# A change to a kernel

A Trainium2 kernel in Tile. Each change is traced through the code before it is run; then its result is given, and at the end why.

## The inputs

From the reference program:

~~~python
kernel_name = 'mk_macaron_d2_jaxref_r8_d865b0'
~~~

The reference program's inputs, by name, type and shape:

~~~text
L0_attn_x: float32 [8, 256, 128]
L0_attn_Wq: float32 [128, 128]
L0_attn_Wk: float32 [128, 128]
L0_attn_Wv: float32 [128, 128]
L0_attn_Wo: float32 [128, 128]
L0_attn_Wbeta: float32 [16, 128]
L0_attn_rms_weight: float32 [128]
L0_ffn_gate_w: float32 [8, 128]
L0_ffn_gate_b: float32 [8]
L0_ffn_w1: float32 [8, 128, 512]
L0_ffn_b1: float32 [8, 512]
L0_ffn_w2: float32 [8, 512, 128]
L0_ffn_b2: float32 [8, 128]
L1_attn_w_qkv: float32 [128, 384]
L1_attn_w_out: float32 [128, 128]
L1_attn_b_out: float32 [128]
L1_attn_gamma: float32 [128]
L1_attn_beta: float32 [128]
L1_ffn_Wg: float32 [128, 8]
L1_ffn_W1: float32 [8, 128, 256]
L1_ffn_W2: float32 [8, 256, 128]
~~~

## The kernel

This version passes the check below. Parts that the changes do not touch are left out, as marked.

~~~python
from contextlib import ExitStack
import concourse.bass as bass
import concourse.tile as tile
from concourse.ap import dram_disjoint_views
from concourse import mybir
from concourse.masks import make_identity
from concourse._compat import with_exitstack
F32 = mybir.dt.float32
I32 = mybir.dt.int32
BF16 = mybir.dt.bfloat16
AF = mybir.ActivationFunctionType
ALU = mybir.AluOpType
AX = mybir.AxisListType
PSUM = bass.MemoryType.PSUM
DRAM = bass.MemoryType.DRAM
P = 128
B, S, D = 8, 256, 128
NH, HD = 16, 8
E = 8
SL = P // B
NT = S // SL
TB = 4
NB = NT // TB
BW = TB * P
CT = TB * SL
F0, F1 = 512, 256
CHUNKS = [(0, 3), (3, 4), (7, 4), (11, 3), (14, 2)]
BANKS = {"h": 3, "y": 2, "m": 2, "f": 1, "gates": 1}
CAP = B * S // E
SORTED = {"f0": 9, "f1": 8}
EPS = 1e-5
QSCALE = 1.0 / HD**0.5
LAGS = {"pe": 0.5, "act": 0.3, "dve": 0.2, "pool": 0.2, "sp": 2.5}
class Weave:
    def __init__(self, load, breathe):
        self.table, self.load = None, load
        self.breathe, self.run_of_rows = breathe, 0
        self.free = dict.fromkeys(("pe", "act", "dve", "pool", "sp"), 0.0)
        self.done = {}
        self.now = 0.0
        self.streams, self.at, self.nexts, self.ranks, self.rank = [], [], [], [], 0
    def also(self, engine, us, lag=0.2):
        self.free[engine] = max(self.now, self.free[engine]) + us
        return self.free[engine] + lag
    def mark(self, key, us=None):
        self.done[key] = self.now if us is None else us
    def spawn(self, stream, rank=None):
        self.ranks.append(self.rank if rank is None else rank)
        self.streams.append(stream)
        self.at.append(self.now)
        self.nexts.append(next(stream, None))
    def run(self, streams):
        for rank, s in streams:
            self.spawn(s, rank)
        streams, at, nexts = self.streams, self.at, self.nexts
        while any(n is not None for n in nexts):
            best = None
            for i, n in enumerate(nexts):
                if n is None:
                    continue
                if n[0] in self.free:
# ... lines 62 to 66 left out
                else:
                    continue
                if best is None or (start, -self.ranks[i], at[i]) < best[:3]:
                    best = start, -self.ranks[i], at[i], i
            if best is None:
                raise RuntimeError([(st.__name__, n) for st, n in zip(streams, nexts) if n])
            start, _, _, i = best
            self.rank = self.ranks[i]
            if nexts[i][0] in self.free:
                engine, us, lag, table = nexts[i] + (None, None, LAGS[nexts[i][0]], None)[len(nexts[i]) :]
                if engine == "pool":
                    if start > self.free["pool"] + 1.0:
# ... lines 79 to 95 left out
def kernel_body(ctx: ExitStack, tc: tile.TileContext, a: dict, out: bass.AP):
    nc = tc.nc
    act, dve, pe, pool = nc.scalar, nc.vector, nc.tensor, nc.gpsimd
    const = ctx.enter_context(tc.tile_pool(name="const", bufs=1))
    work = ctx.enter_context(tc.tile_pool(name="work", bufs=2))
    small = ctx.enter_context(tc.tile_pool(name="small", bufs=3))
    psum = {}
    x = const.tile([P, NT, D], F32, name="x")
    first = CHUNKS[0][1]
    nc.sync.dma_start(out=x[:, :first, :], in_=a["x"][:, :first, :])
    def load(name, cols, queue=nc.sync):
        t = const.tile([P, cols], F32, name=f"w_{name}")
        queue.dma_start(out=t, in_=a[name])
        return t
# ... lines 110 to 112 left out
    ident = const.tile([P, P], F32, name="ident")
    make_identity(nc, ident)
    ones = const.tile([P, P], F32, name="ones")
    pool.memset(ones, 1.0)
    mean_col = const.tile([P, 1], F32, name="mean_col")
    pool.memset(mean_col, 1.0 / D)
    minus_half = const.tile([P, 1], F32, name="minus_half")
    pool.memset(minus_half, -0.5)
    rev = const.tile([P, E], F32, name="rev")
    for e in range(E):
        pool.memset(rev[:, e : e + 1], float(E - e))
    earlier = const.tile([P, P], F32, name="earlier")
# ... lines 125 to 128 left out
    row = const.tile([P, 4], I32, name="row")
    pool.iota(row, pattern=[[0, 4]], base=0, channel_multiplier=1)
    col = const.tile([P, 4], I32, name="col")
    pool.iota(col, pattern=[[1, 4]], base=0, channel_multiplier=0)
    part = const.tile([P, 4], F32, name="part")
    x1 = const.tile([P, NT, D], F32, name="x1")
    pool.memset(x1[:, : (NT + E) // 2, :], 0.0)
    rows0 = load("rows0", 5 * D + NH + 1, act)
    wqT, wkT, wvT, woT, b2 = (rows0[:, i * D : (i + 1) * D] for i in range(5))
    b2 = b2[:E, :]
    wbT, rms_w = rows0[:, 5 * D : 5 * D + NH], rows0[:, 5 * D + NH :]
    rows1 = const.tile([P, 7 * D + E], F32, name="w_rows1")
    wq1, wk1, wv1, w_out, b_out, gamma, beta = (rows1[:, i * D : (i + 1) * D] for i in range(7))
    Wg = rows1[:, 7 * D :]
    def slots_of(n, k=2):
        return (k * n * P + E * (P - 1)) // P
    def bank(tag, k, shape, name):
        return psum["pool"].tile(shape, F32, tag=f"{tag}{k % BANKS[tag]}", name=name, bufs=1)
    def bc(t, n):
        return t.unsqueeze(len(t.shape)).to_broadcast([*t.shape, n])
    def bc_mid(t, n):
        return t.unsqueeze(1).to_broadcast([t.shape[0], n, t.shape[1]])
    def woven(dram, moe, pools):
        scan_room = pools.enter_context(ExitStack())
        scan = scan_room.enter_context(tc.tile_pool(name="scan", bufs=2))
        def breathe():
            pool.tensor_tensor(breath, breath, minus_half.to_broadcast([P, 2]), ALU.pow)
# ... lines 156 to 158 left out
        xd = dram.tile([B, S, D], F32, name="xd", tag="xd", bufs=1)
        n_f = F0 // P
        n_c = len(CHUNKS)
        def vec(n):
            return "dve", 0.07 + 0.00105 * n, 0.14
        tile_no = const.tile([P, slots_of(NT)], F32, name="tile_no")
# ... lines 165 to 168 left out
        before = const.tile([E, 2, E], F32, name="before")
        pool.memset(before, 1.0)
        pool.affine_select(
            out=before[:, 1, :], in_=before[:, 1, :], compare_op=ALU.is_ge, fill=0.0, base=0,
            pattern=[[1, E]], channel_multiplier=-1,
        )
        ones16, earlier16 = (const.tile([P, P], BF16, name=name) for name in ("ones16", "earlier16"))
        before16 = const.tile([E, 2, E], BF16, name="before16")
        breath = const.tile([P, 2], F32, name="breath")
        def constants():
# ... lines 179 to 181 left out
            yield vec(E)
            dve.tensor_copy(before16[:, 1, :], before[:, 1, :])
            yield vec(P)
            dve.tensor_copy(ones16, ones)
# ... lines 186 to 198 left out
        heads_of = const.tile([P, NH], F32, name="heads_of")
# ... lines 200 to 205 left out
        tiny = const.tile([P, 1], F32, name="tiny")
        pool.memset(tiny, 1e-30)
        sooner = const.tile([P, E, E], I32, name="sooner")
# ... lines 209 to 213 left out
        order = const.tile([P, 2], F32, name="order")
        for k in range(2):
            pool.memset(order[:, k : k + 1], float(k))
        centred = const.tile([P, 2, E], F32, name="centred")
# ... lines 218 to 222 left out
        is_sorted = set(calls) - {("in", 0), ("out", n_c - 1)}
        unsorted = [key for key in calls if key not in is_sorted]
        chosen = {}
        sizes = {key: n for key, (_, n) in calls.items()}
        sizes.update(SORTED)
        sorted_tiles = {key: slots_of(sizes[key]) for key in calls if key in is_sorted}
        places = {key: i % 2 for i, key in enumerate(sorted_tiles)}
        rooms = list(sorted_tiles.values())[:2]
        for i in range(2):
            sorted_tiles[f"f{i}"] = slots_of(SORTED[f"f{i}"], 1)
            places[f"f{i}"] = 2 + i
            rooms.append(sorted_tiles[f"f{i}"])
        SQRT, SILU, EXP, GELU = (f"{f}_and_others" for f in ("sqrt", "silu", "exp", "gelu"))
        def inverse_root(v, eps, n, name, tag, bufs):
            ve = small.tile([P, n], F32, name=f"ve{name}", tag=f"rstd{tag}", bufs=bufs)
            yield vec(n)
            dve.tensor_scalar(ve, v, eps, None, ALU.add)
            yield "pool", 0.4 + 0.17 * n
            rs = small.tile([P, n], F32, name=f"rs{name}", tag=f"rs{tag}", bufs=bufs)
            pool.tensor_tensor(rs, ve, minus_half.to_broadcast([P, n]), ALU.pow)
            return rs
        def statistics(src, n, name, tag, bufs=1):
            mv = small.tile([P, n, 2], F32, name=f"mv{name}", tag=f"mv{n}{tag}", bufs=bufs)
            for i in range(n):
                st = small.tile([P, 6], F32, name=f"st{name}_{i}", tag="st", bufs=4)
                yield vec(D)
                dve.bn_stats(st, src[:, i, :])
                yield vec(8)
                dve.bn_aggr(mv[:, i, :], st)
            rs = yield from inverse_root(mv[:, :, 1], EPS, n, name, f"{n}{tag}", bufs)
            off = small.tile([P, n], F32, name=f"off{name}", tag=f"off{n}{tag}", bufs=bufs)
            yield vec(n)
            dve.scalar_tensor_tensor(off, mv[:, :, 0], -1.0, rs, ALU.mult, ALU.mult)
            return rs, off
        def layer_norm(dst, src, n, name, tag, bufs=1):
            rs, off = yield from statistics(src, n, name, tag, bufs)
            yield from normalized(dst, src, n, rs, off)
        def normalized(dst, src, n, rs, off):
            for i in range(n):
                yield "act", 0.28, 0.05
                act.activation(
                    dst[:, i, :], src[:, i, :], AF.Identity, bias=off[:, i : i + 1],
                    scale=rs[:, i : i + 1],
                )
        most = max(*SORTED.values(), *(n for _, n in calls.values()))
        def flat(shape, n, name, tag, dt, bufs, nt=None):
            size = 1
            for m in shape[1:]:
                size *= m
            top = TB if n <= TB else most
            room = size // nt * slots_of(top) if nt and size % nt == 0 else size // n * top
            t = moe.tile([P, room], dt, name=name, tag=f"{tag}{top}", bufs=bufs if top == TB else 1)[:, :size]
            return t if len(shape) == 2 else t.rearrange("p (a b) -> p a b", b=shape[2])
# ... lines 276 to 309 left out
        def centring(i, w):
            b = yield from acquire("m")
            yield "pe", 0.2
            pg = bank("m", b, [P, E], f"pgm{i}")
            pe.matmul(pg, lhsT=ones, rhs=w, start=True, stop=True)
            yield vec(E)
            dve.scalar_tensor_tensor(centred[:, i], pg, -1.0 / D, w, ALU.mult, ALU.add)
            mark(("free", "m", b))
            mark(("centred", i))
        def logits(xT, w, m, name):
            b = yield from acquire("m")
            yield "pe", 0.2 * m
            pl = bank("m", b, [P, TB, E], f"pl{name}")
            for i in range(m):
                pe.matmul(pl[:, i, :], lhsT=xT[:, i * P : (i + 1) * P], rhs=w, start=True, stop=True)
            return b, pl
        def transposed(src, m, name, tag):
            b = yield from acquire("m")
            yield "pe", 0.15 * m
            pt = bank("m", b, [P, TB, P], f"pt{name}")
            for i in range(m):
                pe.transpose(pt[:, i, :], src[:, i, :], ident)
            yield "act", 0.1 + 0.13 * m
            xT = work.tile([P, BW], F32, name=f"xT{name}", tag=tag)[:, : m * P]
            act.copy(xT, pt[:, :m].rearrange("p a b -> p (a b)"))
            mark(("free", "m", b))
            return xT
        def gates(key):
# ... lines 338 to 341 left out
            def own(shape, tag, dt=F32):
                return flat(shape, n, f"{tag}{name}", tag, dt, 1)
            def kept(shape, tag):
                return flat(shape, n, f"{tag}{name}", f"{tag}k", F32, 2)
# ... lines 346 to 348 left out
                def norms():
                    rs, off = yield from statistics(xs, n, name, "g")
                    c["rs"] = rs
                    mark(("statistics", key))
                    yield from normalized(xn, xs, n, rs, off)
                    mark(("normalized", key))
# ... lines 355 to 363 left out
                    dve.tensor_tensor(lg[:, g : g + m, :], pl[:, :m], bc(c["rs"][:, g : g + m], E), ALU.mult)
# ... lines 365 to 376 left out
            for g in range(0, n, TB):
                m = min(TB, n - g)
                big = [
                    moe.tile([P, TB, E, E], F32, name=f"big{name}_{g}_{k}", tag=f"big{k}", bufs=1)[:, :m]
# ... lines 381 to 421 left out
        def turned_gates(key, g, m):
# ... lines 423 to 432 left out
            gT = work.tile([E, BW], F32, name=f"gT{name}_{g}", tag="gT", bufs=1)
# ... lines 434 to 450 left out
        def route(key, then=None, meanwhile=None):
            c = chosen[key]
            n = sizes[key]
            K = c["o"].shape[1]
# ... lines 455 to 457 left out
            def own(shape, tag, dt=F32):
                return flat(shape, n, f"{tag}{name}", tag, dt, 1, nt)
            def kept(shape, tag, dt=I32):
                return flat(shape, n, f"{tag}{name}", f"{tag}k", dt, 2, nt)
# ... lines 462 to 475 left out
            over = moe.tile([E, most], F32, name=f"over{name}", tag="over", bufs=1)[:, :n]
# ... lines 477 to 480 left out
            tiles = moe.tile([E, 1], F32, name=f"tiles{name}", tag="tiles", bufs=1)
            yield vec(n)
            dve.tensor_reduce(tiles, over, AX.X, ALU.add)
            tb = moe.tile([E, P], BF16, name=f"tb{name}", tag="tb", bufs=1)
# ... lines 485 to 492 left out
            sel = moe.tile([P, 2, most, E], F32, name=f"sel{name}", tag="sel", bufs=1)[:, :K, :n, :]
# ... lines 494 to 534 left out
        def dram_rows(i, nt):
            rows = [
                nc.dram_tensor(f"rows_{i}_{k}", [nt * P, D], F32, kind="Internal").ap() for k in range(2)
            ]
            return rows
        def clearing():
            for k, ((rows, _), us) in enumerate(zip(buffers, (15.0, 45.0, 300.0, 340.0))):
                yield "until", us
                n = rows.shape[0] // P
                for r in range(0, n, (NT + E) // 2):
                    m = min(n - r, (NT + E) // 2)
                    yield "sp", 0.4, 2.0
                    sync.dma_start(
                        out=rows[r * P : (r + m) * P].rearrange("(p w) d -> p w d", p=P), in_=x1[:, :m, :]
                    )
                mark(("clear", k))
        buffers = [dram_rows(i, nt) for i, nt in enumerate(rooms)]
        dram_of = {key: buffers[i] for key, i in places.items()}
        WB = 8
        W2 = moe.tile([P, E, F0], F32, name="W2", tag="W2", bufs=1)
# ... lines 555 to 558 left out
        def experts_of(key, t, engine):
            m = min(TB, sorted_tiles[key] - t)
            _, values = nc.values_load_multi_w_load_instructions(
                chosen[key]["te"][0:1, t : t + m], engines=[engine], min_val=0, max_val=E - 1,
                skip_runtime_bounds_check_because="the kernel clamps it",
            )
            return values
        def loading():
            for key in [*calls, *("f0", "f1")]:
# ... lines 568 to 570 left out
                for t in range(sorted_tiles[key] if sort else E):
                    k = len(loaded)
                    if key in calls or t % 2 == 0:
# ... lines 574 to 576 left out
                        room = moe.tile([P, F0 + n_f], F32, name=f"w{k}", tag="w", bufs=WB)
# ... lines 578 to 599 left out
        def take():
            yield "weights", taken[0]
            taken[0] += 1
            return loaded[taken[0] - 1]
        def release():
            mark(("released", released[0]))
            released[0] += 1
        def first(w, f):
            return w[:, f * P : (f + 1) * P]
        def second(e, f):
            if isinstance(e, int):
                return W2[:, e, f * D : (f + 1) * D]
            return W2[:, bass.ds(e, 1), f * D : (f + 1) * D].rearrange("p e d -> p (e d)")
        def second1(e, f):
            cols = slice(F1 + f * D, F1 + (f + 1) * D)
            if isinstance(e, int):
                return l1["W"][:, e, cols]
            return l1["W"][:, bass.ds(e, 1), cols].rearrange("p e d -> p (e d)")
        def bias(w, f):
            return w[:, F0 + f : F0 + f + 1]
        banks = dict.fromkeys(BANKS, 0)
        def claim(tag):
            banks[tag] += 1
            return banks[tag] - 1
        def acquire(tag):
            k = claim(tag)
            if k >= BANKS[tag]:
                yield "free", tag, k - BANKS[tag]
            return k
        def hidden(name):
            return work.tile([P, BW], F32, name=name, tag="h", bufs=2 * F0 // P)
        def emptying(k, us, f, table=None):
            yield "act", us, 0.3, table
            f()
            mark(("free", "h", k))
# ... lines 635 to 661 left out
                        def relu(h=h, ph=ph, w=w, f=f):
                            act.activation(h[:, : n * P], ph[:, : n * P], AF.Relu, bias=bias(w, f))
# ... lines 664 to 692 left out
        XB = 3
        def fetching():
            k = 0
            for key, nt in sorted_tiles.items():
                yield "routed", key
                for t in range(0, nt, TB):
# ... lines 699 to 702 left out
                    xs = moe.tile([P, TB, D], F32, name=f"xs{k}", tag="xs", bufs=XB)
# ... lines 704 to 710 left out
        def experts(key):
# ... lines 712 to 717 left out
            def turn(g):
                if g * TB < nt:
# ... lines 720 to 728 left out
                    xT = moe.tile([P, TB, P], F32, name=f"xT{name}_{g}", tag="xsT", bufs=2)
                    weave.spawn(emptying(k, 0.6, lambda: act.copy(xT[:, :m], pt[:, :m])))
                    turned[g] = xT, k
            def store(k, y, py, t, m):
                yield "act", 0.6
                act.copy(y[:, :m], py[:, :m])
                mark(("free", "y", k))
                yield "sp", 0.4, 3.5
                t0 = t - m + 1
                sync.dma_start(
                    out=ys[t0 * P : (t + 1) * P].rearrange("(q p) d -> p q d", p=P), in_=y[:, :m]
                )
                if t == nt - 1:
                    mark(("computed", key))
            sums = {}
            of = second if key in calls else second1
            def second_of(t, e, h, k):
# ... lines 746 to 756 left out
                if t % TB == TB - 1 or t == nt - 1:
                    m = t % TB + 1
                    y = moe.tile([P, TB, D], F32, name=f"y{name}_{t}", tag="y")
# ... lines 760 to 775 left out
                def relu(h=h, ph=ph, w=w):
                    for f in range(n_f):
                        act.activation(h[:, f, :], ph[:, f, :], AF.Relu, bias=bias(w, f))
                def gelu(h=h, ph=ph):
                    act.activation(h, ph, AF.Gelu)
# ... lines 781 to 789 left out
        YG = 10
        BY_VECTOR = ("in", 1), ("out", n_c - 3), ("out", n_c - 2)
        def combining(key, parts):
# ... lines 793 to 797 left out
            def joined(what, g, m):
# ... lines 799 to 823 left out
                for i in range(m):
                    gates = moe.tile([P, 2, P], F32, name=f"dg{name}_{g}_{i}", tag="dg")
# ... lines 826 to 845 left out
            def back():
                for part in parts:
                    yield from joined(*part)
            weave.spawn(back())
            for j in range(2 * n):
# ... lines 851 to 853 left out
                y = moe.tile([P, D], F32, name=f"yg{name}_{j}", tag="yg", bufs=YG)
# ... lines 855 to 862 left out
        MB = 6
        SOON = 0, 1
        def preparing():
            for c in range(n_c):
                yield "x", ("in", c)
                yield from prepare(c)
        def prepare(c):
# ... lines 870 to 872 left out
            xn = work.tile([P, TB, D], F32, name=f"xn{name}", tag="xn0", bufs=1)
# ... lines 874 to 889 left out
            xT = scan.tile([P, BW], F32, name=f"xT{name}", tag="xTs", bufs=1)
# ... lines 891 to 893 left out
            def by_batch(t):
                return t.rearrange("p b (c s) -> p c b s", s=SL)
            def relayout(i, pp, m, f, free, t):
# ... lines 897 to 901 left out
                sp = scan.tile([m, BW], F32, name=f"sp{name}_{i}", tag=f"sp{i % 2 if i < 3 else i}", bufs=1)
# ... lines 903 to 913 left out
                dt = dram.tile([B, m, ct], F32, name=f"dt{name}_{i}", tag=f"dt{i}_{ct}")
# ... lines 915 to 924 left out
            def project(i, wT, m, f, t):
                k = yield from acquire("h")
                yield "pe", 0.22 * n, 0.05
                pp = bank("h", k, [m, BW], f"pp{name}_{i}")
                pe.matmul(pp[:, :w], lhsT=wT, rhs=xT[:, :w], start=True, stop=True)
                weave.spawn(relayout(i, pp, m, f, ("free", "h", k), t))
            norms_of = {}
            def norm(i, sp):
# ... lines 933 to 935 left out
                sq = scan.tile([P, BW], F32, name=f"sq{name}_{i}", tag="sq", bufs=1)
# ... lines 937 to 948 left out
                dn = dram.tile([B, NH, ct], F32, name=f"dn{name}_{i}", tag=f"dn{i}_{ct}")
# ... lines 950 to 952 left out
                t = small.tile([P, CT], F32, name=f"nr{name}_{i}", tag="nr")[:, :ct]
# ... lines 954 to 956 left out
            def root_of(i, t):
                sq = scan.tile([P, BW], F32, name=f"sq{name}_{i}", tag="sq", bufs=1)
# ... lines 959 to 965 left out
                ss = small.tile([P, CT], F32, name=f"ss{name}_{i}", tag="ss")[:, :ct]
# ... lines 967 to 969 left out
                nr = small.tile([P, CT], F32, name=f"nr{name}_{i}", tag="nr")[:, :ct]
                act.activation(nr, ss, AF.Sqrt, bias=tiny)
                norms_of[i] = nr
            def inverse(i, t):
# ... lines 974 to 979 left out
                ne = small.tile([P, CT], F32, name=f"ne{name}_{i}", tag="ne")[:, :ct]
                yield vec(ct)
                dve.tensor_scalar(ne, nr, 1e-6, None, ALU.add)
                ri = small.tile([P, CT], F32, name=f"ri{name}_{i}", tag="ri")[:, :ct]
# ... lines 984 to 988 left out
            k, v, q = (scan.tile([P, HD, CT], F32, name=f"t{name}_{i}", tag=f"t{i}", bufs=1)[:, :, :ct] for i in range(3))
            bt = scan.tile([P, CT], F32, name=f"bt{name}", tag="bt")[:, :ct]
# ... lines 991 to 1004 left out
            kn = scan.tile([P, CT, HD + 1], F32, name=f"kn{name}", tag="kn")[:, :ct]
# ... lines 1006 to 1009 left out
            kb = scan.tile([P, CT, HD], F32, name=f"kb{name}", tag="kb")[:, :ct]
            half = small.tile([P, CT], F32, name=f"half{name}", tag="half", bufs=2)[:, :ct]
# ... lines 1012 to 1015 left out
            prepared[c] = kn, kb, v
            if not c:
                weave.spawn(making_room(c, v))
            mark(("prepared", c))
            weave.spawn(queries(c, q, inverse))
        def making_room(c, v):
# ... lines 1022 to 1024 left out
            for i in range(n):
# ... lines 1026 to 1028 left out
                M = scan.tile([P, SL, HD, HD + 1], F32, name=f"M{name}_{i}", tag="M", bufs=MB)
# ... lines 1030 to 1033 left out
        def queries(c, q, inverse):
            n = CHUNKS[c][1]
            inv = yield from inverse(2, q)
            qn = scan.tile([P, CT, HD], F32, name=f"qns{c}", tag="qn")[:, : n * SL]
            yield "pool", 0.2 + 0.3 * n
            pool.tensor_tensor(qn, q.rearrange("p h t -> p t h"), bc(inv, HD), ALU.mult)
            prepared[c, "q"] = qn
            mark(("queries", c))
        def scanning():
            last = None
            for c in range(n_c):
                yield "room", CHUNKS[c][0]
                yield "prepared", c
                last = yield from steps(c, last)
        def steps(c, last):
# ... lines 1049 to 1051 left out
            end = small.tile([P, HD, HD], F32, name=f"end{c}", tag="end", bufs=2)
            def M(t):
                return states[t0 + t // SL][:, t % SL] if t < ct else end
# ... lines 1055 to 1059 left out
            def e_of(t, mk):
                e = small.tile([P, HD], F32, name=f"e{c}_{t}", tag="e")
                dve.tensor_reduce(e, mk, AX.X, ALU.add)
                return e
            def mk_of(t, name):
                mk = small.tile([P, HD, HD + 1], F32, name=f"mk{c}_{name}", tag="mk")
                dve.tensor_tensor(mk, M(t), bc_mid(kn[:, t + 1], HD), ALU.mult)
                return mk
            m0 = small.tile([P, HD, HD], F32, name=f"m0{c}", tag="u")
# ... lines 1069 to 1071 left out
            r = small.tile([P, HD], F32, name=f"r{c}_0", tag="r")
            dve.tensor_tensor(r, m0k, v[:, :, 0], ALU.subtract)
            for t in range(ct):
# ... lines 1075 to 1077 left out
                if more:
                    yield "dve", 0.09, 0.0
                    rk = small.tile([P, HD], F32, name=f"rk{c}_{t}", tag="rk")
                    dot = small.tile([P, 1], F32, name=f"dot{c}_{t}", tag="dot")
# ... lines 1082 to 1085 left out
                u = small.tile([P, HD, HD], F32, name=f"u{c}_{t}", tag="u")
# ... lines 1087 to 1092 left out
                if more:
                    yield "dve", 0.1, 0.05
                    r = small.tile([P, HD], F32, name=f"r{c}_{t + 1}", tag="r")
# ... lines 1096 to 1102 left out
        def finishing():
            for c in range(n_c):
                yield from finish(c)
        def finish(c):
# ... lines 1107 to 1109 left out
            o = scan.tile([P, BW], F32, name=f"o{name}", tag="o", bufs=1)
            o = o[:, : n * P].rearrange("p (d t) -> p d t", d=HD)
            yield "queries", c
            for i in range(n):
# ... lines 1114 to 1116 left out
                M = states.pop(t0 + i)
                ts = slice(i * SL, (i + 1) * SL)
                qm = scan.tile([P, SL, HD, HD], F32, name=f"qm{name}_{i}", tag="qm")
# ... lines 1120 to 1129 left out
            do = dram.tile([P, HD, ct], F32, name=f"do{name}", tag=f"do{ct}")
            sync.dma_start(out=do, in_=o)
            yield "sp", 0.4, 4.2
            ot = scan.tile([P, BW], F32, name=f"ot{name}", tag="ot", bufs=1)
# ... lines 1134 to 1136 left out
            oT = scan.tile([P, TB, B, SL], F32, name=f"oT{name}", tag="oT", bufs=1)
            act.copy(oT[:, :n], ot.rearrange("p b (c s) -> p c b s", s=SL))
            yield "act", 0.2 + 0.13 * n
            o2 = scan.tile([P, TB, B, SL], F32, name=f"o2{name}", tag="o2", bufs=1)
# ... lines 1141 to 1143 left out
            for i in range(n):
# ... lines 1145 to 1147 left out
                )
            ri = yield from inverse_root(pr[:, :n], 1e-6, n, name, f"{n}o", 1)
            yield "pe", 0.23 * n
            pw = bank("f", 0, [P, TB, D], f"pw{name}")
# ... lines 1152 to 1161 left out
        def routing():
            for key in calls:
                if key == ("in", 1):
                    weave.spawn(centring(0, gwT))
                if key == ("in", 1):
                    yield ("constants",)
                if key[0] == "out":
                    yield "finished", key[1]
                    if key[1] > 1:
                        yield "x", ("out", key[1] - 2)
                yield from gates(key)
        def tensor():
            for key in calls:
                yield from experts(key) if key in is_sorted else dense(key)
        def adds():
            for key in calls:
                if key not in is_sorted:
                    yield from adding(key)
        def combines():
            for key in calls:
                if key == ("in", 2):
                    yield from combining(
                        key, [(("in", c), t - t0, n) for c, (t, n) in enumerate(CHUNKS) if c > 1]
                    )
                elif key in is_sorted:
                    yield from combining(key, [(key, 0, calls[key][1])])
        likely = {}
        def like(c, p0):
# ... lines 1190 to 1193 left out
            def own(shape, tag):
                if tag == "p":
                    return p0[:, t0 : t0 + n]
                if last:
                    return one(shape, f"{tag}{name}")
                return one([P, NT, *shape[2:]], f"{tag}{name}", f"c{tag}")[:, :n]
            mv = small.tile([P, TB, 2], F32, name=f"mv{name}", tag="mv4h")[:, :n]
            for i in range(n):
                st = small.tile([P, 6], F32, name=f"st{name}_{i}", tag="st", bufs=4)
                yield vec(D)
                dve.bn_stats(st, xs[:, i, :])
                yield vec(8)
                dve.bn_aggr(mv[:, i, :], st)
            xT = yield from transposed(xs, n, name, "xTTrue")
            b, pl = yield from logits(xT, centred[:, 1], n, name)
            rs = yield from inverse_root(mv[:, :, 1], EPS, n, name, f"{n}h", 3)
            lg = own([P, n, E], "gate")
            yield vec(n * E)
            dve.tensor_tensor(lg, pl[:, :n], bc(rs, E), ALU.mult)
            mark(("free", "m", b))
            yield from softmax(lg, n, own)
            mark(("liked", c))
        def liking():
# ... lines 1217 to 1220 left out
            pd = dram.tile([B, S, E], F32, name="pd", tag="pd", bufs=1)
# ... lines 1222 to 1235 left out
        def moving():
# ... lines 1237 to 1239 left out
            for c, (t0, n) in enumerate(CHUNKS):
# ... lines 1241 to 1248 left out
                for half in range(2):
                    if not t0 < (half + 1) * NT // 2 <= t0 + n:
                        continue
                    yield "sp", 0.4, 2.5
                    sync.dma_start(
                        out=x1.rearrange("p (b q) d -> p q b d", q=2)[:, half],
                        in_=xd[:, half * P : (half + 1) * P, :].rearrange("b s d -> s b d"),
                    )
                    mark(("x1", half), weave.now + 2.5)
        l1 = {}
        def opening():
            yield "finished", n_c - 1
            scan_room.close()
            l1["room"] = pools.enter_context(tc.tile_pool(name="layer1", bufs=2))
# ... lines 1263 to 1275 left out
        def one(shape, name, tag=None, bufs=1, dt=F32):
            return l1["room"].tile(shape, dt, name=name, tag=tag or name, bufs=bufs)
        GROUPS = {
            "f0": [[2 * b + q for b in range(*bs)] for q, bs in ((0, (0, 4)), (0, (4, B)), (1, (0, 3)), (1, (3, 6)), (1, (6, B)))],
            "f1": [list(range(i, i + TB)) for i in range(0, NT, TB)],
        }
        FEW = {"f0": (1, 3, 4), "f1": (2, 3)}
        ALL = {"f0": (0, 2), "f1": (0, 1)}
        def few_of(key):
            return range(NT - SORTED[key], NT)
        def tiles_of(t, g):
            return t[:, g[0] : g[-1] + 1 : g[1] - g[0]]
        def heads(key):
            yield "room", "layer1"
            c = chosen[key] = dict(xT={})
            if key == "f1":
                c["lg"] = one([P, NT, E], f"lg{key}", "lg")
            c["xn"] = moe.tile([P, most * D], F32, name=f"xn{key}", tag=f"xn{most}", bufs=1)[
                :, : SORTED[key] * D
            ].rearrange("p (n d) -> p n d", d=D)
            for k, g in enumerate(GROUPS[key]):
                weave.spawn(head(key, k, g))
            if key == "f1":
                for k in range(len(GROUPS[key])):
                    yield "head", key, k
            yield from choosing(key)
        def head(key, k, g):
            c = chosen[key]
            if key == "f0":
                yield "x1", GROUPS[key][k][0] % 2
            else:
                yield "attended", g[0] // 2
                yield "attended", g[-1] // 2
            size = len(g)
            dense_too = k in ALL[key]
            src = tiles_of(x1, g)
            name = f"{key}{k}"
            if dense_too:
                xn = moe.tile([P, TB * D], F32, name=f"xn{name}", tag=f"xn{TB}", bufs=1)[:, : size * D]
                xn = xn.rearrange("p (n d) -> p n d", d=D)
                m = ALL[key].index(k)
                yield "through", (unsorted[-2:] if key == "f0" else [("f0", 0), ("f0", 2)])[m]
                yield from head_norm(xn, src, c, k, name)
                xT = c["xT"][k] = yield from transposed(xn, size, name, "xTFalse")
                if key == "f1":
                    b, pl = yield from logits(xT, Wg, size, name)
                    yield vec(size * E)
                    dve.tensor_copy(tiles_of(c["lg"], g), pl[:, :size])
                    mark(("free", "m", b))
            elif key == "f0":
                rows = tiles_of(c["xn"], [t - NT + SORTED[key] for t in g])
                weave.spawn(head_norm(rows, src, c, k, name))
            else:
                rows = tiles_of(c["xn"], [t - NT + SORTED[key] for t in g])
                weave.spawn(head_norm(rows, src, c, k, name))
                yield "centred", 1
                xT = yield from transposed(src, size, name, "xTTrue")
                b, pl = yield from logits(xT, centred[:, 1], size, name)
                yield "rs", name
                yield vec(size * E)
                dve.tensor_tensor(tiles_of(c["lg"], g), pl[:, :size], bc(c["rs", k], E), ALU.mult)
                mark(("free", "m", b))
            mark(("head", key, k))
        def head_norm(xn, src, c, k, name):
            m = src.shape[1]
            mv = small.tile([P, TB, 2], F32, name=f"mv{name}", tag="mv4h")[:, :m]
            for i in range(m):
                st = small.tile([P, 6], F32, name=f"st{name}_{i}", tag="st", bufs=4)
                yield vec(D)
                dve.bn_stats(st, src[:, i, :])
                yield vec(8)
                dve.bn_aggr(mv[:, i, :], st)
            rs = c["rs", k] = yield from inverse_root(mv[:, :, 1], EPS, m, name, f"{m}h", 3)
            mark(("rs", name))
            for i in range(m):
                yield vec(D)
                dve.tensor_scalar(
                    xn[:, i, :], src[:, i, :], mv[:, i, 0:1], rs[:, i : i + 1], ALU.subtract, ALU.mult
                )
            mark(("xn", name))
        def choosing(key):
            c = chosen[key]
            after = dict(took="ex", sc="sd", fe="barred", fr="ex")
            def own(shape, tag, dt=F32):
                return one(shape, f"{tag}{key}", f"c{after.get(tag, tag)}", dt=dt)
            yield ("masks",)
            if key == "f0":
                yield "likely", 0
                p = likely["p"]
# ... lines 1365 to 1367 left out
            thr = small.tile([P, E], F32, name=f"thr{key}", tag="thr")
# ... lines 1369 to 1371 left out
            def many(t, k):
                return t.unsqueeze(2).to_broadcast([P, k, half, E])
            for rnd in range(10):
                cand = small.tile([P, 7, E], F32, name=f"cand{key}_{rnd}", tag="cand")
# ... lines 1376 to 1383 left out
                def sums(h, pc=pc, ge=ge, rnd=rnd):
                    yield "pe", 0.3, 0.25
                    for t in range(h * half, (h + 1) * half):
                        pe.matmul(pc, lhsT=all_ones, rhs=ge[:, :, t], start=t == 0, stop=t == NT - 1)
                    mark(("counted", key, rnd, h))
# ... lines 1389 to 1398 left out
                ok = small.tile([P, 8, E], F32, name=f"ok{key}_{rnd}", tag="ok")
# ... lines 1400 to 1405 left out
                thr = small.tile([P, E], F32, name=f"thr{key}_{rnd}", tag="thr")
                yield vec(8 * E)
                dve.tensor_reduce(thr, ok.rearrange("p k e -> p e k"), AX.X, ALU.max)
            if key == "f0":
                yield "likely", 1
                p = likely["p1"]
# ... lines 1412 to 1443 left out
            yield from first_largest(sc, NT, own([P, NT], "fm"), oh, own)
            o = oh[:, NT - SORTED[key] :, :]
            c.update(both=o, o=o.unsqueeze(1))
            for k in FEW[key]:
                yield "xn", f"{key}{k}"
            mark(("normalized", key))
            def gating():
                gate = own([P, NT, E], "gate")
                yield vec(P)
                dve.scalar_tensor_tensor(gate, oh, 0.5, p, ALU.mult, ALU.mult)
                c["gate"] = gate
                mark(("gate", key))
                mine = own([P, SORTED[key]], "mine")
                yield vec(SORTED[key] * E)
                dve.tensor_reduce(mine, gate[:, NT - SORTED[key] :], AX.X, ALU.add)
                c["mine"] = mine
                mark(("mine", key))
            yield from route(key, meanwhile=gating())
        def everyone(key):
            n_f = F1 // P
            before = None
            yield ("through", unsorted[-1]) if key == "f0" else ("weights of", 4 * B - 1)
            c = chosen[key]
            order = [(k, e) for k in ALL[key] for e in range(E)]
            for n, (k, e) in enumerate(order + [(None, None)]):
                hs = []
                m = len(GROUPS[key][k]) if k is not None else 0
                if e == 0:
                    yield "head", key, k
                if before:
                    yb = yield from acquire("y")
                    py = bank("y", yb, [P, TB, D], f"py{key}_{n}")
                for f in range(n_f):
                    if k is not None:
                        hb = yield from acquire("h")
                        yield "pe", 0.1 + 0.22 * m, 0.2
# ... lines 1480 to 1485 left out
                        def gelu(h=h, ph=ph):
                            act.activation(h, ph, AF.Gelu)
                        weave.spawn(emptying(hb, 0.2 + 0.1 * m, gelu, GELU))
                        hs.append((h, hb))
                    if before:
                        mb = len(GROUPS[key][before[2]])
                        for i in range(f * mb // n_f, (f + 1) * mb // n_f):
                            for b in before[1]:
                                yield "free", "h", b
                            yield "pe", 0.5, 0.2
                            for ff in range(n_f):
                                pe.matmul(
                                    py[:, i, :], lhsT=before[0][ff][:, i * P : (i + 1) * P],
                                    rhs=second1(before[3], ff), start=ff == 0, stop=ff == n_f - 1,
                                )
                if before:
                    weave.spawn(settling(key, py, yb, before[2], before[3], n), 3 if ("gate", key) in weave.done else None)
                if e == E - 1:
                    mark(("through", (key, k)))
                before = [h for h, _ in hs], [b for _, b in hs], k, e
        SHARED = 12
        added = {}
        kept = dict.fromkeys(("f0", "f1"), 0)
        def settling(key, py, yb, k, e, n):
            c = chosen[key]
            m = len(GROUPS[key][k])
            src = py
            waits = ("gate", key) not in weave.done
            if waits:
                i = kept[key]
                kept[key] += 1
                if key == "f1" and i >= E:
                    yield "weighed", 4 * B - 1
                yield "act", 0.2 + 0.1 * m, 0.15
# ... lines 1520 to 1525 left out
            yield "gate", key
            for i, t in enumerate(GROUPS[key][k]):
                yield "dve", 0.28, 0.0
                dve.scalar_tensor_tensor(
                    x1[:, t, :], src[:, i, :], c["gate"][:, t, e : e + 1], x1[:, t, :], ALU.mult, ALU.add
                )
            if not waits:
                mark(("free", "y", yb))
            added[key, k] = added.get((key, k), 0) + 1
            if added[key, k] == E:
                for t in GROUPS[key][k]:
                    mark(("moved", key, t))
        def returning(key):
# ... lines 1539 to 1543 left out
            def back():
                for j, t in enumerate(tiles):
                    yield "got", key, j
                    yield "dve", 0.35, 0.0
                    dve.scalar_tensor_tensor(
                        x1[:, t, :], got.pop(j), c["mine"][:, j : j + 1], x1[:, t, :], ALU.mult, ALU.add
                    )
                    mark(("moved", key, t))
            weave.spawn(back())
            for j in range(len(tiles)):
                yield "pool", 1.27, 0, "rows" if key == "f0" else None
                y = moe.tile([P, D], F32, name=f"yg{key}_{j}", tag="yg", bufs=YG)
                pool.indirect_dma_start(
# ... lines 1557 to 1561 left out
        def storing():
            for b in range(B):
                yield "moved", "f1", 2 * b
                yield "moved", "f1", 2 * b + 1
                yield "sp", 0.4
                sync.dma_start(
                    out=out[b].rearrange("(q s) d -> s q d", s=P), in_=x1[:, 2 * b : 2 * b + 2, :]
                )
        H1 = HD + 1
        SCORE_BANKS = ["h", "m", "h", "f", "h", "m"]
        s_no = [0]
        made, vs, relued = {}, [], {}
        def s_bank(shape, name):
            return (yield from s_banks([(shape, name)]))[0]
        def s_banks(wanted):
            got = []
            for _ in wanted:
                tag = SCORE_BANKS[s_no[0] % len(SCORE_BANKS)]
                s_no[0] += 1
                got.append((tag, claim(tag)))
            for tag, k in got:
                if k >= BANKS[tag]:
                    yield "free", tag, k - BANKS[tag]
            return [
                (bank(tag, k, shape, name), ("free", tag, k)) for (tag, k), (shape, name) in zip(got, wanted)
            ]
        def projecting():
# ... lines 1589 to 1597 left out
            for b in range(B):
                for t in (2 * b, 2 * b + 1):
                    yield "moved", "f0", t
                if b > 1:
                    yield "weighed", 4 * b - 5
# ... lines 1603 to 1605 left out
        def project(b):
            xn = one([P, 2, D], f"xna{b}", "xna", 2)
            yield from layer_norm(xn, x1[:, 2 * b : 2 * b + 2], 2, f"a{b}", "a")
            pt, free = yield from s_bank([P, 2, P], f"pta{b}")
            yield "pe", 0.35, 0.2
# ... lines 1611 to 1619 left out
            if b == B - 1:
                xs = x1[:, 2 * b : 2 * b + 2, :]
                yield "pool", 0.75
                pool.tensor_tensor(xs, xs, bc_mid(beta, 2), ALU.add)
# ... lines 1624 to 1652 left out
        def scoring():
            for n in range(4 * B):
# ... lines 1655 to 1657 left out
                if n == 0:
                    for t in GROUPS["f0"][ALL["f0"][1]]:
                        yield "moved", "f0", t
                if n == 4:
                    yield "all of", "f0"
                if n > 2:
                    yield "weighed", n - 3
# ... lines 1665 to 1679 left out
        def relu_of(n, g, ps, free, w, left):
            if g % 2:
                yield "act", 0.55, 0.1
                act.activation(w, ps, AF.Relu)
            else:
                yield "dve", 0.65, 0.1
                dve.tensor_scalar(w, ps, 0.0, None, ALU.max)
            mark(free, weave.now - 0.6)
            left[0] -= 1
            if not left[0]:
                mark(("weights of", n))
        def weighing():
# ... lines 1692 to 1716 left out
        def summing(b, j, pa, yb, sums):
            yield "act", 0.58, 0.15
            act.copy(sums[:, j - 1 : j + 1, :], pa)
            mark(("free", "y", yb))
            if j == 3:
                weave.spawn(attended(b, sums), 3)
        def attended(b, sums):
            xb = made[b][3]
            on = one([P, 2, NH, HD], f"on{b}", "on", 2)
            for qc in range(2):
# ... lines 1727 to 1734 left out
                den = small.tile([P, 4, 4], F32, name=f"den{b}_{qc}", tag="den")
                yield vec(16)
                dve.tensor_scalar(den, pq[:, :, :, HD], 1e-6, None, ALU.add)
                rd = small.tile([P, 4, 4], F32, name=f"rd{b}_{qc}", tag="rd")
# ... lines 1739 to 1763 left out
            if b == B - 1:
                mv = small.tile([P, 2, 2], F32, name=f"mvy{b}", tag="mvl")
                for i in range(2):
                    st = small.tile([P, 6], F32, name=f"sty{b}_{i}", tag="st", bufs=4)
# ... lines 1768 to 1802 left out
    with tc.tile_pool(name="psum", bufs=2, space=PSUM) as psum["pool"], tc.tile_pool(
        name="dram", bufs=2, space=DRAM
    ) as dram, tc.tile_pool(name="moe", bufs=2) as moe, ExitStack() as pools, tc.manual_schedule(
# ... lines 1806 to 1822 left out
    def wide(v):
        return np.broadcast_to(v, (P, v.shape[-1]))
# ... lines 1825 to 1845 left out
def kernel(**inputs):
# ... lines 1847 to 1850 left out
    for name, v in _layout(inputs).items():
        arrays[f"in_{name}_dram"] = v
        args[name] = nc.dram_tensor(
            f"in_{name}_dram", v.shape, mybir.dt.from_np(v.dtype), kind="ExternalInput"
        ).ap()
    out = nc.dram_tensor("out_0_dram", (B, S, D), F32, kind="ExternalOutput").ap()
# ... lines 1857 to 1861 left out
~~~

## The check

Each version is built for the chip and then run in the instruction-level simulator with its race detector on. The run must end, and the outputs must be finite and agree with the reference within bounds. A version can fail by a data race, a semaphore race, a deadlock, NaN or inf, wrong values, a read of memory that it has not written, or a refusal by the build. The simulator fills memory that was never written with NaN and refuses most reads of bytes that still belong to an earlier tile. Tile gives a tile its slot at its first write; tiles of one tag take their slots in the order in which the code first writes them, while other ready work may be reordered; a deadlock over slots is found when the kernel is built. The race detector takes semaphore waits and drains, with what follows from them, as order. Queue order serves between TensorE's matmuls and transposes, except in the row-tile case below; on another engine it does not order a compute instruction's write after an earlier compute instruction's read, whatever the distance. It also counts as data races, when nothing orders them, two engines on one PSUM bank and 32-partition quadrant, reads included; two matmuls from different row tiles of one tiling mode into one bank and quadrant; and two Pool instructions in which different Q7 cores both read or both write the same 16 partitions, the cores being counted from each operand's start partition. A wait on an engine's compute instruction covers its earlier compute instructions. Most reads of SBUF or PSUM bytes last written under another tensor's name are refused, padding included.

## Change 1, to the kernel above

~~~diff
--- before.py
+++ after.py
@@ -27,7 +27,7 @@
 CHUNKS = [(0, 3), (3, 4), (7, 4), (11, 3), (14, 2)]
 BANKS = {"h": 3, "y": 2, "m": 2, "f": 1, "gates": 1}
 CAP = B * S // E
-SORTED = {"f0": 9, "f1": 8}
+SORTED = {"f0": 10, "f1": 8}
 EPS = 1e-5
 QSCALE = 1.0 / HD**0.5
 LAGS = {"pe": 0.5, "act": 0.3, "dve": 0.2, "pool": 0.2, "sp": 2.5}
@@ -1276,11 +1276,11 @@
         def one(shape, name, tag=None, bufs=1, dt=F32):
             return l1["room"].tile(shape, dt, name=name, tag=tag or name, bufs=bufs)
         GROUPS = {
-            "f0": [[2 * b + q for b in range(*bs)] for q, bs in ((0, (0, 4)), (0, (4, B)), (1, (0, 3)), (1, (3, 6)), (1, (6, B)))],
+            "f0": [[2 * b + q for b in range(*bs)] for q in range(2) for bs in ((0, 3), (3, 6), (6, B))],
             "f1": [list(range(i, i + TB)) for i in range(0, NT, TB)],
         }
-        FEW = {"f0": (1, 3, 4), "f1": (2, 3)}
-        ALL = {"f0": (0, 2), "f1": (0, 1)}
+        FEW = {"f0": (1, 2, 4, 5), "f1": (2, 3)}
+        ALL = {"f0": (0, 3), "f1": (0, 1)}
         def few_of(key):
             return range(NT - SORTED[key], NT)
         def tiles_of(t, g):
@@ -1302,7 +1302,7 @@
         def head(key, k, g):
             c = chosen[key]
             if key == "f0":
-                yield "x1", GROUPS[key][k][0] % 2
+                yield "x1", k // 3
             else:
                 yield "attended", g[0] // 2
                 yield "attended", g[-1] // 2
@@ -1314,7 +1314,7 @@
                 xn = moe.tile([P, TB * D], F32, name=f"xn{name}", tag=f"xn{TB}", bufs=1)[:, : size * D]
                 xn = xn.rearrange("p (n d) -> p n d", d=D)
                 m = ALL[key].index(k)
-                yield "through", (unsorted[-2:] if key == "f0" else [("f0", 0), ("f0", 2)])[m]
+                yield "through", (unsorted[-2:] if key == "f0" else [("f0", k0) for k0 in ALL["f0"]])[m]
                 yield from head_norm(xn, src, c, k, name)
                 xT = c["xT"][k] = yield from transposed(xn, size, name, "xTFalse")
                 if key == "f1":
@@ -1464,10 +1464,10 @@
             before = None
             yield ("through", unsorted[-1]) if key == "f0" else ("weights of", 4 * B - 1)
             c = chosen[key]
+            m = len(GROUPS[key][ALL[key][0]])
             order = [(k, e) for k in ALL[key] for e in range(E)]
             for n, (k, e) in enumerate(order + [(None, None)]):
                 hs = []
-                m = len(GROUPS[key][k]) if k is not None else 0
                 if e == 0:
                     yield "head", key, k
                 if before:
@@ -1488,8 +1488,7 @@
                         weave.spawn(emptying(hb, 0.2 + 0.1 * m, gelu, GELU))
                         hs.append((h, hb))
                     if before:
-                        mb = len(GROUPS[key][before[2]])
-                        for i in range(f * mb // n_f, (f + 1) * mb // n_f):
+                        for i in range(f * m // n_f, (f + 1) * m // n_f):
                             for b in before[1]:
                                 yield "free", "h", b
                             yield "pe", 0.5, 0.2
~~~

### Trace

1. The hunks in order.
- `SORTED["f0"]` goes from 9 to 10. It feeds `sizes`, `sorted_tiles["f0"]`, `rooms`, `most`, `few_of`, `c["xn"]`, `mine` and `oh[:, NT - SORTED[key] :, :]`.
- `GROUPS["f0"]` goes from five groups to six.
- `FEW["f0"]` becomes (1, 2, 4, 5) and `ALL["f0"]` becomes (0, 3).
- `head` waits on `"x1", k // 3` for f0.
- The "through" keys awaited by the f1 heads come from `ALL["f0"]`.
- `everyone` takes one `m` per key, from the first dense group, and drops `mb`. It touches the "h" and "y" banks through the index ranges.

2. Group contents. For q=0 the groups are [0,2,4], [6,8,10], [12,14]. For q=1 they are [1,3,5], [7,9,11], [13,15]. ALL covers tiles 0 to 5 and FEW covers 6 to 15. `few_of("f0")` is range(6, 16), ten tiles. The two sets are disjoint and cover all 16, so no tile gets a second or a missing expert sum.

3. Slices. `t[:, g[0] : g[-1] + 1 : g[1] - g[0]]` gives 12:15:2 for [12,14] and 13:16:2 for [13,15]. In `c["xn"]` the rows are t-6: [0,2,4], [6,8], [1,3,5], [7,9]. All ten rows of `[:, : SORTED[key] * D]` are written. Every group has at least two members, so `g[1]` exists. `choosing` waits on `"xn"` for f01, f02, f04 and f05, and `head_norm` marks these names. The routed rows have writers.

4. Halves. k=0,1,2 wait on ("x1", 0) and k=3,4,5 on ("x1", 1). `moving` loads `x1.rearrange("p (b q) d -> p q b d", q=2)[:, half]`, so half 0 holds the even tiles. Groups 0 to 2 are even, 3 to 5 odd. The gate matches the bytes read.

5. "through" marks. `everyone` does `mark(("through", (key, k)))` at e = 7 for k in ALL, so the f0 marks are 0 and 3. The f1 heads wait on exactly these. For f0, m = `ALL[key].index(k)` is 0 or 1, indexing `unsorted[-2:]`. `scoring` uses `GROUPS["f0"][ALL["f0"][1]]`, again [1,3,5]. No printed line waits for ("f0", 2).

6. `everyone`. For f0 both dense groups have 3 tiles, for f1 both have 4. Trip 0: `before` is None, two hidden blocks are made, m=3. Trip 1: f=0 takes range(0, 1), f=1 takes range(1, 3). Trip 8 changes to k=3 with `before` of group 0, again 3 tiles, so the shared m is right for both uses. Last trip (None, None): m stays 3, `k is not None` guards the hidden matmuls, and the ranges still cover 0 to 2. Each column block of `py` gets its start and stop pair; ff=0 and ff=1 run back to back before the next i. `start` clears bits over the bank, not data, as the Trainium skill's PSUM page says, so a finished block keeps its sum. `settling` reads m=3 blocks, all written. Lines 1480-1485 are left out and use the same m.

7. Slot bound. `slots_of(10, 1)` = (1280 + 1016) // 128 = 17, formerly 16. Eight experts with 1280 rows in total need at most that many 128-row tiles. `tile_no` has `slots_of(16)` = 39 columns. `rooms` takes 17 from `sorted_tiles["f0"]`, so the DRAM rows are 17·128. Clearing covers m=12 then m=5, within the `x1` prefix of 12 tiles. Padding rows stay written.

8. Does the lone last tile break something? 17 = 4·4 + 1, so at t=16 `experts_of` has m = min(4, 1) = 1 and `te[0:1, 16:17]` is in range. In `second_of`, `t == nt - 1` gives m = 1; `store` writes ys[2048:2176], 128 rows, q=1. `turn(g)` guards with `g * TB < nt`, and g=4 passes at 16 < 17. The call ("in", 2), described by `combining` as the chunks with c > 1, has 9 tiles and `slots_of(9)` = (2304 + 1016) // 128 = 25, whose remainder is also 1; the arithmetic is the same.

9. Weight rooms. `if key in calls or t % 2 == 0` starts a room for each pair; t=16 starts one alone and f1's t=0 starts another, so no pair straddles keys. f1 has `slots_of(8, 1)` = 2040 // 128 = 15, odd as well. Lines 574-599 are left out, so the wait index there is not known; this remains an unseen point.

10. `most` becomes 10. `flat` gives tags of top 10 to every n > TB, with room size//n·10, or size//nt·27 where nt divides the size. For f0, could n·E = 80 be taken for an nt shape? 80 % 17 = 12, and 10 % 17 is not 0, so no. For in2, 27 ≥ 25 columns; for f0, 27 ≥ 17. `over` and `sel` slice `:n` of 10. `c["xn"]` under tag xn10 is [P, 1280] in both `heads` and the flat formula. Growth is 512 bytes for xn plus tens of bytes per small tag; the total cannot be formed from the printed lines.

11. Gathers. `returning` now issues 10 gathers into tag "yg" with `YG = 10`; `back` consumes j in order, so slots are freed in write order. `mine` is [P, 10] with 10 columns reduced from `gate[:, 6:]`, and j runs to 9. `x1[:, t, :]` is touched once per sorted tile.

12. Slots of "mv4h". It lives in `small` with 3 buffers and stays live until the last `tensor_scalar` of `head_norm`. Could interleaving need four? Half 0 formerly started groups 0 and 1, now 0, 1 and 2. Half 1 formerly started 2, 3, 4, now 3, 4, 5. So three streams per half, equal to the buffers: each `bn_aggr` first write finds a slot when one half is active alone. `like` also uses the tag, and a `like` still waiting for its `m` bank beside half 0 would make four. A fourth `bn_aggr` placed on VectorE ahead of the first stream's `tensor_scalar` would be a cycle. Against that, `like` only keeps `mv` until its small add, and half 0 starts after the round trip through `xd`. `rs3h` and `rstd3h` hold three each; one half uses two, `like` of chunk 3 one. This stays a possibility depending on the issue order, not a shown failure.

13. Progress. `projecting` waits for moved f0 tiles 2b, 2b+1: b=0..2 use dense tiles, b=3 starts on sorted tile 6. `storing` waits on the same set, and `scoring` n=4 on ("all of", "f0"); tile 6 is marked by `back` rather than by `settling`. In the printed part, `returning` waits on nothing from weighing, so no ring appears.

14. Weighing. Index sets, marks, ranges and slot counts agree on every printed line. The riskiest new access is the shared `m` in `everyone`, closed by both dense groups of each key being equal in size (3 and 3, 4 and 4). Remaining doubts, in order: the "mv4h" slots when three half-0 heads meet `like`, the unseen room index in `loading`, and SBUF growth of about a KiB. None is certain, so a pass is the forecast.

Verdict before the run: it passes the check (chance of passing: 79 in 100).

### Result

The version deadlocked.

~~~text
DeadlockException: Deadlock detected!
Tile mvl0_8121 (needed by I-8131, InstBNStatsAggregate from kernel.py::1206) is waiting for a slot of tag 'mv4h' of pool 'small' (bufs=3); all of that tag's slots are held by mvf00_8057, mvf01_8053, mvf02_8055.
If the tiles on a line above must be live at the same time, raise bufs= for their tag or give some of them another tag.
  line 1856, in kernel: with tile.TileContext(nc) as tc:
~~~

## Trying a fix

Step 12 names this fault. The three holders `mvf00`, `mvf01`, `mvf02` are the half-0 heads, the third one added by the new `GROUPS`; `mvl0`, from `like`'s `bn_aggr`, needs a fourth slot of "mv4h" against bufs=3. Both printed allocations of that tag need more slots.

~~~diff
--- before.py
+++ after.py
@@ -1198,5 +1198,5 @@
                     return one(shape, f"{tag}{name}")
                 return one([P, NT, *shape[2:]], f"{tag}{name}", f"c{tag}")[:, :n]
-            mv = small.tile([P, TB, 2], F32, name=f"mv{name}", tag="mv4h")[:, :n]
+            mv = small.tile([P, TB, 2], F32, name=f"mv{name}", tag="mv4h", bufs=5)[:, :n]
             for i in range(n):
                 st = small.tile([P, 6], F32, name=f"st{name}_{i}", tag="st", bufs=4)
@@ -1339,5 +1339,5 @@
         def head_norm(xn, src, c, k, name):
             m = src.shape[1]
-            mv = small.tile([P, TB, 2], F32, name=f"mv{name}", tag="mv4h")[:, :m]
+            mv = small.tile([P, TB, 2], F32, name=f"mv{name}", tag="mv4h", bufs=5)[:, :m]
             for i in range(m):
                 st = small.tile([P, 6], F32, name=f"st{name}_{i}", tag="st", bufs=4)
~~~

Five slots hold the three half-0 heads and the `like` tile, with one to spare. The tile is 32 bytes per partition, so the cost is 64 bytes on top of the growth from `most`. Tag "rs3h" would hold f00, f01 and l0, exactly its three slots; a half-1 head arriving early could still need a fourth. The space total and that order are the open risks; a pass is more likely. Chance of passing: 77 in 100.

The patched version passed the check.

The run confirms that more slots for "mv4h" remove the deadlock in the check; the patched version was not run on a chip. It cures the fault and keeps all six groups, at the price of two more slots, 64 bytes per partition. Four slots would cover the tiles that the message names, and no run tested whether the fifth is needed. The three slots of "rs3h" sufficed in the order that was built; another order might need more there.

## Why change 1 failed

The rule is in the check's text: Tile gives a slot at the first write, and a deadlock over slots is found when the kernel is built. A head frees its slot only after its last `tensor_scalar`, which also needs the reciprocal root from Pool. Likely those reads stood behind the blocked write on VectorE. Before the change half 0 had two groups, which left one slot of three for `like`.

On a chip. The build stops while the instructions are being ordered, so no program exists and nothing reaches a chip.

The trace in hindsight. Step 12 went wrong in its close. It counted three half-0 streams plus `like` against three buffers and named the cycle, then set it aside: "`like` only keeps `mv` until its small add, and half 0 starts after the round trip through `xd`". That treats `like` as an early holder. The failing order is the reverse: the heads hold all three slots and `like` asks last. How long `like` keeps its tile is then irrelevant, and no printed line makes half 0 wait for `like`.

Step 14 then ranked this doubt first and still forecast a pass. Its "slot counts agree on every printed line" is false for `mv4h`, where step 12 had counted a possible four tiles against three slots. Step 12's "`like` of chunk 3" leaves out chunk 0, which also has three tiles. Step 13 says that `storing` waits on the same set as `projecting`. That is false for `storing`, which waits on the marks of f1. Step 14's "about a KiB" has no sum behind it, as step 10 says that the total cannot be formed. The patched version built, so its SBUF space sufficed.

To carry over. When a change adds concurrent woven streams that share a tag with another stream, count all holders that can precede each first write against `bufs`. Dismiss the excess only where the code shows that some holder's last read can run without the write that waits for its slot, for example because a wait puts that write after the read.
